# A change to a kernel

A Trainium2 kernel in Tile. Each change is traced through the code before it is run; then its result is given, and at the end why.

## The inputs

From the reference program:

~~~python
kernel_name = 'mk_conv_preact_d2_conv_nchw16_601811'
def setup_inputs(seed: int = 0):
    np.random.seed(seed)
    _w = jnp.asarray
    def _rec_inputs():
        import jax
        import jax.numpy as jnp
        _gk = jax.random.key(seed)
        x = -0.0003929 + 0.9999 * jax.random.normal(jax.random.fold_in(_gk, 1), (16, 16, 256, 256), jnp.float32)
        return x
    x = _rec_inputs()
    def _L0_conv_setup():
        import jax, jax.numpy as jnp
        import numpy as np
        K_SIZE = 3
        PAD = K_SIZE // 2
        def _diag_L(n, k):
            half = k // 2
            d = np.zeros(n, dtype=np.float32)
            d[:half] = 1.0
            d[n - half:] = 1.0
            if 2 * half < k:
                d[half] = 1.0
            return d
        def _circular_pad(w, H, W, k, p):
            w = jnp.roll(jnp.pad(jnp.flip(w, -1), ((0, 0), (0, 0), (0, 0), (0, W - k))), -p, axis=-1)
            w = jnp.roll(jnp.pad(jnp.flip(w, -2), ((0, 0), (0, 0), (0, H - k), (0, 0))), -p, axis=-2)
            return w
        key = jax.random.key(seed)
        kx, kw = jax.random.split(key)
        x = jax.random.normal(kx, (16, 16, 256, 256), dtype=jnp.float32)
        weight = jax.random.normal(kw, (16, 16, 3, 3), dtype=jnp.float32) * (2.0 / (16 * 9)) ** 0.5
        return {'x': x, 'weight': weight}
    _L0_conv_all = _L0_conv_setup()
    _L0_conv_in = {k: v for k, v in _L0_conv_all.items() if k in ('weight', )}
    del _L0_conv_all
    def _L1_conv_setup():
        import jax, jax.numpy as jnp
        import numpy as np
        TWO_PI = 2.0 * np.pi
        def _fftfreq(n, d):
            k = (jnp.arange(n) + n // 2) % n - n // 2
            return k.astype(jnp.float32) / (n * d)
        key = jax.random.key(seed)
        ks = jax.random.split(key, 7)
        B, Cin, Cout, Ny, Nx, M1, M2 = (16, 16, 16, 256, 256, 4, 4)
        scale = 1.0 / (Cin * Cout)
        def crand(k, shape):
            kr, ki = jax.random.split(k)
            return (scale * jax.random.uniform(kr, shape) + 1j * scale * jax.random.uniform(ki, shape)).astype(jnp.complex64)
        x = jax.random.normal(ks[0], (B, Cin, Ny, Nx), dtype=jnp.float32)
        ty = jnp.arange(Ny, dtype=jnp.float32).reshape(1, Ny)
        tx = jnp.arange(Nx, dtype=jnp.float32).reshape(1, Nx)
        weights_pole1 = crand(ks[1], (Cin, Cout, M1))
        weights_pole2 = crand(ks[2], (Cin, Cout, M2))
        weights_residue = crand(ks[3], (Cin, Cout, M1, M2))
        return {'x': x, 'ty': ty, 'tx': tx, 'weights_pole1': weights_pole1, 'weights_pole2': weights_pole2, 'weights_residue': weights_residue}
    _L1_conv_all = _L1_conv_setup()
    _L1_conv_in = {k: v for k, v in _L1_conv_all.items() if k in ('ty', 'tx', 'weights_pole1', 'weights_pole2', 'weights_residue', )}
    del _L1_conv_all
    return {
        "x": x,
        "L0_conv_weight": _L0_conv_in["weight"],
        "L1_conv_ty": _L1_conv_in["ty"],
        "L1_conv_tx": _L1_conv_in["tx"],
        "L1_conv_weights_pole1": _L1_conv_in["weights_pole1"],
        "L1_conv_weights_pole2": _L1_conv_in["weights_pole2"],
        "L1_conv_weights_residue": _L1_conv_in["weights_residue"],
    }
~~~

## The kernel

This version passes the check below. Parts that the changes do not touch are left out, as marked.

~~~python
from contextlib import ExitStack
import numpy as np
import concourse.bass as bass
import concourse.tile as tile
from concourse import mybir
from concourse._compat import with_exitstack
FP = mybir.dt.float32
AF = mybir.ActivationFunctionType
ALU = mybir.AluOpType
AX = mybir.AxisListType
PSUM = bass.MemoryType.PSUM
DRAM = bass.MemoryType.DRAM
B = 16
C = 16
N = 256
P = 128
PI = float(np.pi)
@with_exitstack
def conv_then_laplace_kernel(ctx: ExitStack, tc: tile.TileContext, a: dict, out: bass.AP):
    nc = tc.nc
    x = a["x"]
    cp = ctx.enter_context(tc.tile_pool(name="const", bufs=1))
    dp = ctx.enter_context(tc.tile_pool(name="scratch", bufs=1, space=DRAM))
    def load_consts():
        for t, src in later_loads:
            nc.sync.dma_start(out=t, in_=src)
    later_loads = []
    def const(name, shape, home=cp):
        t = home.tile(shape, FP, name=name, tag=name)
        later_loads.append((t, a[name]))
        return t
    cols = const("cols", [P, 24])
    proj = cp.tile([P, 2, B, 16, 2], FP, name="proj", tag="proj")
    def pitched(name, rows, row, *split):
        t = dp.tile([P, rows * (row + 256) + 1024], FP, name=name, tag=name)
        t = t[:, 0 : rows * (row + 256)].rearrange("p (r n) -> p r n", r=rows)[:, :, 0:row]
        return t.rearrange("p r (i j n) -> p r i j n", i=split[0], j=split[1]) if split else t
    vD = []
    for b in range(B // 4):
        t = dp.tile([P, C, 8 * N + 256], FP, name=f"vD{b}", tag=f"vD{b}")
        vD.append(t[:, :, 0 : 8 * N].rearrange("p c (b h x) -> p c b h x", b=4, h=2))
    aD = pitched("aD", 2 * C, N * B)
    yD = pitched("yD", 2 * C, N * B, 4, 4)
    cD = dp.tile([P, 4, 8, N], FP, name="cD", tag="cD")
    hD = dp.tile([7, 2, 16, C * C * 4], FP, name="hD", tag="hD")
    eD = [dp.tile([n, P, C, 2, P], FP, name=f"eD{n}", tag=f"eD{n}") for n in (2, 1)]
    def omega(o, k, d):
        nc.vector.tensor_scalar(o, k, d, 2.0 * PI, ALU.mult, ALU.mult)
    step = cp.tile([P, 2, 2], FP, name="step", tag="step")
    rd = cp.tile([P, 2], FP, name="rd", tag="rd")
    later_loads.append((step[:, 0], a["ty"][:, 0:2].to_broadcast([P, 2])))
    later_loads.append((step[:, 1], a["tx"][:, 0:2].to_broadcast([P, 2])))
    def inverse_steps():
        nc.vector.tensor_tensor(rd, step[:, :, 1], step[:, :, 0], ALU.subtract)
        nc.vector.tensor_scalar(rd, rd, float(N), None, ALU.mult)
        nc.vector.reciprocal(rd, rd)
    ptab = ExitStack()
    tp = ptab.enter_context(tc.tile_pool(name="tables", bufs=1))
    kmask = const("kmask", [P, C], tp)
    fold2 = const("fold2", [P, 2, 64], tp)
    vmr = tp.tile([P, 2, B, C], FP, name="vmr", tag="vmr")
    tabE = tp.tile([P, C + 1, P], FP, name="tabE", tag="tabE")
    tabO = tp.tile([P, C + 1, P], FP, name="tabO", tag="tabO")
    hB = tp.tile([P, 2, C, P], FP, name="hB", tag="hB")
    coef = [tp.tile([P, C, 4, 4, 2], FP, name=f"coef{j}", tag=f"coef{j}") for j in range(2)]
    later_loads.append((tabE[:, 0], a["trig"][:, 0]))
    later_loads.append((tabO[:, C], a["trig"][:, 1]))
    p1 = ExitStack()
    wp = p1.enter_context(tc.tile_pool(name="conv_w", bufs=1))
    xp = p1.enter_context(tc.tile_pool(name="xt", bufs=5))
    vp = p1.enter_context(tc.tile_pool(name="v_pair", bufs=3))
    fp = p1.enter_context(tc.tile_pool(name="v_far", bufs=2))
    jp = p1.enter_context(tc.tile_pool(name="junk", bufs=1))
    sp = p1.enter_context(tc.tile_pool(name="stats", bufs=2))
    sw = p1.enter_context(tc.tile_pool(name="setup", bufs=1))
    pc = p1.enter_context(tc.tile_pool(name="p_conv", bufs=6, space=PSUM))
    pst = p1.enter_context(tc.tile_pool(name="p_stat", bufs=1, space=PSUM))
    psu = p1.enter_context(tc.tile_pool(name="p_setup", bufs=1, space=PSUM))
    p1.enter_context(tc.manual_schedule())
    PARTS = range(0, 19, 2)
    def load_part(t, b, h, i, j):
        nc.sync.dma_start(
            out=t[:, i:j].rearrange("p (n r) x -> p n (r x)", r=2),
            in_=x[b][:, 8 * h + i // 2 : 8 * h + j // 2, 0 : 2 * (N + 2)],
        )
    def load_x(b, h):
        t = xp.tile([P, 18, N + 2], FP, name="xt", tag="xt")
        for i, j in zip(PARTS, PARTS[1:]):
            load_part(t, b, h, i, j)
        return t
    halves = {0: [load_x(0, 0), load_x(0, 1)]}
    def load1(name, shape, pool=wp):
        t = pool.tile(shape, FP, name=name, tag=name)
        nc.sync.dma_start(out=t, in_=a[name])
        return t
# ... lines 96 to 103 left out
    ones = tp.tile([P, P], FP, name="ones", tag="ones")
    nc.vector.memset(ones, 1.0)
    tiny = wp.tile([P, 8], FP, name="tiny", tag="tiny")
    nc.vector.memset(tiny, 1e-5)
    wsum = wp.tile([P, 2, 4, 32], FP, name="wsum", tag="xe")[:, 0]
    taps = wp.tile([P, 8], FP, name="taps", tag="taps")
    def sum_taps():
        nc.vector.tensor_reduce(wsum[:, 0], wband.rearrange("p h t m -> p m (h t)"), AX.X, ALU.add)
        nc.vector.tensor_scalar(wsum[:, 0], wsum[:, 0], 0.25, None, ALU.mult)
        for c in range(1, 4):
            nc.vector.tensor_copy(wsum[:, c], wsum[:, 0])
        ps = pst.tile([P, 512], FP, name="ps_stat", tag="ps_stat")
        nc.tensor.matmul(
            ps[:, 0:8], lhsT=wsum.rearrange("p c m -> p (c m)"), rhs=own, start=True, stop=True
        )
        nc.vector.tensor_scalar(taps, ps[:, 0:8], 16.0, None, ALU.mult)
    def newton(sd, var, tmp):
        st3 = nc.vector.scalar_tensor_tensor
        nc.vector.reciprocal(tmp, sd)
        st3(tmp, tmp, 0.5, var, ALU.mult, ALU.mult)
        st3(sd, sd, 0.5, tmp, ALU.mult, ALU.add)
    def x_stats(b):
        st = sp.tile([P, C, 6], FP, name="xst", tag="xst")
        def moments(j):
            r0 = 1 + 2 * (j % 8)
            nc.vector.bn_stats(st[:, j, :], halves[b][j // 8][:, r0 : r0 + 2, 1 : N + 1])
# ... lines 130 to 133 left out
        q = sp.tile([P, 80], FP, name="xq", tag="xq")
# ... lines 135 to 139 left out
        each = wp.tile([P, 2, P], FP, name="xe", tag="xe")
        st3 = nc.vector.scalar_tensor_tensor
        def gather():
            nc.vector.bn_aggr(both, st)
            for j in range(2):
                st3(each[:, j], pick, both[:, j : j + 1], pick, ALU.mult, ALU.mult)
        yield 16, gather
        ps = []
        def spread():
            ps.append(pst.tile([P, 512], FP, name="ps_stat", tag="ps_stat"))
            nc.tensor.matmul(
                ps[0][:, 0:N],
                lhsT=ones,
                rhs=each.rearrange("p s k -> p (s k)"),
                start=True,
                stop=True,
            )
        yield 13, spread
        def variances():
            z = ps[0][:, 0:N].rearrange("p (s g m) -> p s g m", s=2, g=8)
            d, dd = (each[:, j].rearrange("p (g m) -> p g m", g=8) for j in range(2))
            nc.vector.tensor_reduce(sm.rearrange("p (s g) -> p s g", s=2), z, AX.X, ALU.add)
            total = mu.unsqueeze(2).to_broadcast([P, 8, 16])
            st3(d, total, -1 / 16, z[:, 0], ALU.mult, ALU.add)
            st3(dd, d, 1.0, d, ALU.mult, ALU.mult)
            nc.vector.tensor_reduce(ss, dd, AX.X, ALU.add)
            st3(ss, ss, 1.0, sm[:, 8:16], ALU.mult, ALU.add)
            st3(var, ss, 1 / 16, tiny, ALU.mult, ALU.add)
        yield 11, variances
        yield 8, lambda: nc.scalar.activation(sd, var, AF.Sqrt)
        wc = sp.tile([P, 2, 3, 32], FP, name="wc", tag="wc")
# ... lines 171 to 188 left out
    sums = tp.tile([P, B, 12], FP, name="sums", tag="sums")
    shift = tp.tile([P, B], FP, name="shift", tag="shift")
    shift2 = tp.tile([P, B], FP, name="shift2", tag="shift2")
    def mirror(g, b, u, pair, hi):
        both, lo = pair[:, :, :, 0], pair[:, :, :, 1]
        nc.vector.scalar_tensor_tensor(
            both, lo, 1.0, hi, ALU.mult, ALU.add, accum_out=sums[:, b, u : u + 1]
        )
        nc.gpsimd.tensor_tensor(lo, lo, hi, ALU.subtract)
        folded.extend((g + 7 + k, b, u, pair, *divmod(k, 2)) for k in range(4))
        squared.append((g + 5, lambda: square(both, 4 + 2 * u, b, bias=shift2[:, b : b + 1])))
        squared.append((g + 7, lambda: square(lo, 5 + 2 * u, b)))
    def square(t, col, b, **by):
        junk = jp.tile([P, 4, N], FP, name="junk", tag="junk")
        nc.scalar.activation(
            junk,
            t.rearrange("p r j x -> p (r j) x"),
            AF.Square,
            accum_out=sums[:, b, col : col + 1],
            **by,
        )
    def conv(g):
        for c in range(4):
            for r in range(4):
# ... lines 213 to 217 left out
                if n == 0 and c == 0:
                    acc[r] = pc.tile([P, 2, N], FP, name="ps_conv", tag="ps_conv")
# ... lines 220 to 228 left out
        for r in (0, 1) if g % 6 == 5 else (2, 3) if g % 6 == 2 else ():
# ... lines 230 to 233 left out
            if r == 0:
                pair = vp.tile([P, 2, 2, 2, N], FP, name="pair", tag="pair")
                acc["v", 0] = pair, pair[:, :, :, 1]
            elif r == 2:
                far = fp.tile([P, 2, 2, N], FP, name="far", tag="far")
# ... lines 239 to 254 left out
    vs = tp.tile([P, 5, B], FP, name="vs", tag="vs")
    vrhs = tp.tile([P, 2, B, C], FP, name="vrhs", tag="vrhs")
    def v_stats(b0, b1, bank):
        bs, nb = slice(b0, b1), b1 - b0
        n = 16.0 * 512
        v2, d, mean, mu, e = (vs[:, j, bs] for j in range(5))
        tt, ts, st = (
            nc.vector.tensor_tensor,
            nc.vector.tensor_scalar,
            nc.vector.scalar_tensor_tensor,
        )
        nc.vector.tensor_reduce(mean, sums[:, bs, 0:4], AX.X, ALU.add)
        nc.vector.tensor_reduce(v2, sums[:, bs, 4:12], AX.X, ALU.add)
        ts(mean, mean, 1 / n, None, ALU.mult)
        tt(d, mean, shift[:, bs], ALU.add)
        tt(d, d, d, ALU.mult)
        st(v2, v2, 0.5 / n, d, ALU.mult, ALU.subtract)
        yield
        ps = bank()[:, 0:nb]
        nc.tensor.matmul(ps, lhsT=g128, rhs=mean, start=True, stop=True)
        yield
        nc.vector.tensor_copy(mu, ps)
        tt(d, mean, mu, ALU.subtract)
        tt(d, d, d, ALU.mult)
        tt(e, v2, d, ALU.add)
        r = vrhs[:, :, bs]
        shape = [P, nb, C]
        for j, z in enumerate((mean, e)):
            tt(
                r[:, j],
                m16.unsqueeze(1).to_broadcast(shape),
                z.unsqueeze(2).to_broadcast(shape),
                ALU.mult,
            )
        yield
        ps = bank()[:, 0 : 2 * nb * C]
        nc.tensor.matmul(
            ps, lhsT=ones, rhs=r.rearrange("p s b c -> p s (b c)"), start=True, stop=True
        )
        yield
        pm, pv = (
            ps[:, nb * C * j : nb * C * (j + 1)].rearrange("p (b c) -> p b c", b=nb)
            for j in range(2)
        )
        var, sd = r[:, 0], r[:, 1]
        ts(var, pv, 1e-5, None, ALU.add)
        nc.scalar.activation(sd, var, AF.Sqrt)
        ts(vmr[:, 1, bs], pm, -4.0, None, ALU.mult)
        yield
        newton(sd, var, vmr[:, 0, bs])
        nc.vector.reciprocal(vmr[:, 0, bs], sd)
    def make_poles():
        pz = sw.tile([P, 6 * 32, 16], FP, name="s_pz", tag="s_h")
# ... lines 308 to 312 left out
        top = sw.tile([P, 2], FP, name="s_top", tag="s_top")
# ... lines 314 to 335 left out
        rows = hD.rearrange("c s a n -> (c s) a n")
# ... lines 337 to 341 left out
    def make_hat(side):
        hatT = wp.tile([P, 6 * N], FP, name="hatT", tag="hatT")
        hatT = hatT[:, 0 : 2 * N].rearrange("p (j e t) -> p j e t", j=2, e=2)
        nc.sync.dma_start(out=hatT, in_=a[f"hatT{side}"])
        om = sw.tile([P, 3], FP, name="s_kcol", tag="s_kcol")
# ... lines 347 to 350 left out
        for half in range(2):
            five = sw.tile([P, 6, n], FP, name="s_h", tag="s_h")
            pr, npi, m, sq, nb = tiles = [five[:, j] for j in range(5)]
            g, b2 = (sw.tile([P, n], FP, name=t, tag=t) for t in ("s_den0", "s_den1"))
# ... lines 355 to 395 left out
            for eo in range(2):
                hv = to[eo].rearrange("p i (m r) -> p i m r", r=2)[:, 8 * half : 8 * half + 8]
                for ri, parts in enumerate(((pr, sq), (npi, nb))):
                    def mm(ps, eo=eo, parts=parts):
                        for j, src in enumerate(parts):
                            nc.tensor.matmul(
                                ps, lhsT=hatT[:, j, eo], rhs=src, start=j == 0, stop=j == 1
                            )
                    def evict(ps, o=hv[:, :, :, ri]):
                        nc.scalar.copy(o, ps.rearrange("p (i m) -> p i m", i=8))
                    jobs.append((mm, evict, left))
            while left[0]:
                yield
    def make_coef():
        rs = sw.tile([P, C, 4, 2], FP, name="s_rs", tag="s_rs")
# ... lines 411 to 413 left out
        u = sw.tile([P, 4, C, 4], FP, name="s_u", tag="s_u")
# ... lines 415 to 428 left out
    def make_c():
        space = wp.tile([P, 6 * N], FP, name="s_space", tag="hatT")
# ... lines 431 to 453 left out
        nm1 = sw.tile([P, 1], FP, name="s_nm1", tag="s_nm1")
# ... lines 455 to 463 left out
        parts = sw.tile([P, 6, 2 * N], FP, name="s_parts", tag="s_h")
        for k0 in range(0, C, 2):
# ... lines 466 to 468 left out
            den = sw.tile([P, 2, N], FP, name="s_cden", tag=f"s_den{at}")
# ... lines 470 to 509 left out
            for i0 in range(0, 4, 2):
                def mm(ps, i0=i0, num=num, w=w):
                    ps = ps.rearrange("p (i n) -> p i n", i=2)
                    for ii in range(2):
                        for odd in range(2):
                            halves_of = num[:, odd].rearrange("p (h n) -> p h n", h=2)
                            for st in range(2):
# ... lines 517 to 523 left out
                                )
                def evict(ps, i0=i0, c4=c4, k0=k0):
                    c = c4[:, i0 : i0 + 2]
                    ps = ps.rearrange("p (i n) -> p i n", i=2)
                    nc.scalar.copy(c, ps)
                    for odd in range(2):
                        rows = slice(64 * odd + 32, 64 * odd + 64)
                        nc.scalar.copy(c[rows, :, 0:N:P], ps[rows, :, P::-P])
                    if i0:
                        nc.sync.dma_start(out=cD[:, :, k0 // 2], in_=c4)
# ... lines 534 to 536 left out
    def chain(*gens):
        for gen in gens:
            yield from gen
# ... lines 540 to 552 left out
    def run_jobs(g, banks):
        for bank in banks:
            if jobs:
                mm, evict, left = jobs.pop(0)
                ps = bank.tile([P, 512], FP, name="ps_setup", tag=tags[bank])
                mm(ps)
                evicted.append((g + 1, lambda ps=ps, evict=evict: evict(ps), left))
        while evicted and evicted[0][0] <= g:
            _, evict, left = evicted.pop(0)
            evict()
            left[0] -= 1
    tags = {psu: "ps_setup", pst: "ps_stat"}
    slots = {11: (psu,), 3: (psu, pst), 19: (psu, pst)}
    early = v_stats(0, B - 4, lambda: pst.tile([P, 512], FP, name="ps_stat", tag="ps_stat"))
    for g in range(24 * B + 3):
        conv(g)
        past = g - 24 * (B - 4)
        if past in (12, 17, 20, 25, 28, 31):
            next(early, None)
        b, n = divmod(g, 24)
        if b + 2 < B and n % 12 > 2:
            h, k = n // 12, n % 12 - 3
            if k == 0:
                halves.setdefault(b + 2, []).append(
                    xp.tile([P, 18, N + 2], FP, name="xt", tag="xt")
                )
            load_part(halves[b + 2][h], b + 2, h, PARTS[k], PARTS[k + 1])
        for b, gen in at_step.get(g, ()):
            going.append([b, gen, next(gen)])
        for it in list(going):
            while it[2] is not None and g >= 24 * it[0] - it[2][0]:
                it[2][1]()
                it[2] = next(it[1], None)
            if it[2] is None:
                going.remove(it)
        run_jobs(g, (psu,) if n in slots and 12 <= past <= 31 else slots.get(n, ()))
        next(tables, None)
    for g in range(24 * B + 3, 48 * B):
        run_jobs(g, (psu, pst))
        if next(tables, "end") == "end" and not jobs and not evicted:
            break
    p1.close()
    p1 = ExitStack()
    def pool(stage, name, bufs=1, **kw):
        return stage.enter_context(tc.tile_pool(name=name, bufs=bufs, reuse_waits="tile", **kw))
# ... lines 598 to 607 left out
    u0 = pool(p1, "u0")
# ... lines 609 to 612 left out
    kp.tile([P, 1024], FP, name="between", tag="between")
    sgn = bp.tile([P, 2], FP, name="sgn", tag="sgn")
    m, n = cols[:, 16:17], cols[:, 17:18]
    def load_v(i, b0, eng=nc.sync):
        s = sp.tile([P, 4, 2, N], FP, name="s", tag="s")
        for j in range(0, 4, 2):
            eng.dma_start(out=s[:, j : j + 2], in_=vD[b0 // 4][:, i, j : j + 2])
        return s.rearrange("p b h x -> p h b x")
    def fold(i, b0, s):
        vf = f1.tile([P, 2, 2, 4, P], FP, name="vf", tag="vf")
# ... lines 623 to 628 left out
        vq = fp.tile([P, 2, 2, 4, 2, 64], FP, name="vq", tag="vq")
        def again(xo, eng):
            lo, hi = vf[:, xo, :, :, 0:64], vf[:, xo, :, :, P - 1 : 63 : -1]
            eng.tensor_tensor(vq[:, xo, :, :, 0], lo, hi, ALU.add)
            eng.tensor_tensor(vq[:, xo, :, :, 1], lo, hi, ALU.subtract)
        again(0, nc.vector)
        nc.vector.tensor_tensor(vf[:, 1], lo, hi, ALU.subtract)
        again(1, nc.gpsimd)
        return vq.rearrange("p e o b h x -> p e o b (h x)")
    def lines(i, b0, vf, t, j):
        for xo in range(2):
            ps = pa.tile([P, 512], FP, name="ps_y", tag="ps_y")
            nc.tensor.matmul(
                ps[:, 0:N],
                lhsT=vf[:, xo, 0, j],
                rhs=tabE[:, 0 : i + 2 : i + 1],
                start=True,
                stop=False,
                skip_group_check=True,
            )
            nc.tensor.matmul(
                ps[:, P : P + N],
                lhsT=vf[:, xo, 1, j],
                rhs=tabO[:, i : C + 1 : C - i],
                start=False,
                stop=True,
                skip_group_check=True,
            )
            nc.scalar.activation(
                t[:, xo, j].rearrange("p l n -> p (l n)"),
                ps[:, 0:384],
                AF.Copy,
                scale=vmr[:, 0, b0 + j, i : i + 1],
            )
    def columns(i, b0, t, spec, psd):
# ... lines 664 to 674 left out
        for j in range(0, 4, 2):
            ps = [px.tile([P, 2, 2, P], FP, name="ps_x", tag="ps_x") for _ in range(2)]
# ... lines 677 to 691 left out
        for j, even, odd in pairs:
            q = kpp.tile([P, 2, P, 2], FP, name="q", tag="q")
            nc.scalar.copy(q, odd)
            qs.append(q)
        for (j, even, odd), q in zip(pairs, qs):
# ... lines 697 to 701 left out
        return pairs, qs
    def first_slots(b0, spec, pairs, qs):
        flat = spec.rearrange("p r f b -> p (r f) b")
        for (j, even, odd), q in zip(pairs, qs):
            bs = slice(b0 + j, b0 + j + 2)
            nc.vector.tensor_copy(flat[:, 0:385:384, bs], even[:, :, 0])
            nc.gpsimd.tensor_tensor(
                flat[:, 256:127:-128, bs],
                q[:, :, 0],
                sgn.unsqueeze(2).to_broadcast([P, 2, 2]),
                ALU.mult,
            )
    def project(i, psd):
        for part in range(2):
            cf = coef[part][:, i].rearrange("p k q s -> p (k q s)")
            cf = cf.unsqueeze(1).to_broadcast([P, B, 32])
            ac = proj[:, part].rearrange("p b m s -> p b (m s)")
            if i == 0:
                nc.vector.tensor_tensor(ac, psd, cf, ALU.mult)
            else:
                pr = prp.tile([P, B, 32], FP, name="pr", tag="pr")
                nc.vector.tensor_tensor(pr, psd, cf, ALU.mult)
                nc.gpsimd.tensor_tensor(ac, ac, pr, ALU.add)
    units = [(i, b0) for i in range(C) for b0 in range(0, B, 4)]
    p2 = ExitStack()
    kp = pool(p2, "m_const", side="right")
    up = {"v": pool(p2, "v", side="right"), "u0": u0}
    p2k = kp.tile([P, 32, 2], FP, name="p2k", tag="p2k")
    nc.sync.dma_start(out=p2k, in_=a["pole2_k"])
    omg = kp.tile([P, 33, 4], FP, name="kgrp", tag="kgrp")
    nc.sync.dma_start(out=omg, in_=a["kgrp"])
    mcol = kp.tile([P, 11], FP, name="mcol", tag="mcol")
# ... lines 734 to 738 left out
    prU = kp.tile([P, 4, 32], FP, name="prU", tag="prU")
    pims = kp.tile([P, 32], FP, name="pims", tag="pims")
    def first_constants():
        omega(omg, omg, rd[:, 1:2])
        nc.vector.tensor_scalar(pims, p2k[:, :, 1], sset, None, ALU.mult)
        nc.vector.tensor_tensor(prU[:, 0], p2k[:, :, 0], p2k[:, :, 0], ALU.mult)
        nc.vector.tensor_scalar(prU[:, 1], p2k[:, :, 0], m0, -1.0, ALU.mult, ALU.mult)
        nc.vector.tensor_scalar(prU[:, 2], p2k[:, :, 0], m1, -1.0, ALU.mult, ALU.mult)
    def weights(g):
        shape = [P, 32, 4]
        u = up["u" if g else "u0"].tile([P, 3, 32, 4], FP, name="u", tag="u")
        w, den, e = (u[:, j] for j in range(3))
        pr2, pre, pim = (prU[:, j].unsqueeze(2).to_broadcast(shape) for j in range(3))
        nc.vector.tensor_tensor(
            w,
            omg[:, g].unsqueeze(1).to_broadcast(shape),
            pims.unsqueeze(2).to_broadcast(shape),
            ALU.subtract,
        )
        nc.vector.tensor_tensor(den, w, w, ALU.mult)
        nc.vector.tensor_tensor(den, den, pr2, ALU.add)
        yield
        nc.vector.reciprocal(den, den)
        nc.vector.scalar_tensor_tensor(e, w, m1, pre, ALU.mult, ALU.add)
        nc.vector.scalar_tensor_tensor(w, w, nm0, pim, ALU.mult, ALU.add)
        yield
        v = up["v"].tile([P, 32, 2, 4], FP, name="v", tag="v")
        nc.vector.tensor_tensor(v[:, :, 0], e, den, ALU.mult)
        nc.vector.tensor_tensor(v[:, :, 1], w, den, ALU.mult)
        if g == 0:
            yield
        wt = wp.tile([P, 4, 8, 32], FP, name="w", tag="w")
        v2 = v.rearrange("p a r s -> p a (r s)")
        w4 = wt.rearrange("p a k (i m) -> p (a k) i m", i=4)
        if g == 0:
            for i in range(4):
                nc.scalar.activation(w4[:, :, i], v2, AF.Copy, scale=m4[:, i : i + 1])
            return wt
        full = [P, 32, 4, 8]
        nc.gpsimd.tensor_tensor(
            w4,
            v2.unsqueeze(2).to_broadcast(full),
            m4.unsqueeze(1).unsqueeze(3).to_broadcast(full),
            ALU.mult,
        )
        return wt
    loaded = {u: load_v(*units[u], nc.sync if u else nc.gpsimd) for u in range(3)}
    vq = fold(*units[0], loaded.pop(0))
    nc.vector.memset(sgn[:, 0:1], -1.0)
    nc.vector.memset(sgn[:, 1:2], 1.0)
    rest = v_stats(B - 4, B, lambda: pa.tile([P, 512], FP, name="ps_y", tag="ps_y"))
    last, first_weights = None, weights(0)
    for u in range(len(units) + 1):
        at = units[u] if u < len(units) else None
        if at is not None:
            now = vq
            t = lp.tile([P, 2, 4, 3, P], FP, name="t", tag="t")
            if u + 1 < len(units):
                vq = fold(*units[u + 1], loaded.pop(u + 1))
                if u + 3 < len(units):
                    loaded[u + 3] = load_v(*units[u + 3])
                if u < 2:
                    next(rest)
            for j in range(2):
                lines(*at, now, t, j)
        if last is not None:
            i, b0 = last[:2]
            if b0 == 0:
                spec = (a0, a1)[i % 2].tile([P, 2, N, B], FP, name="spec", tag="spec")
                psd = pd.tile([P, B, 32], FP, name="psd", tag="psd")
            done = columns(*last, spec, psd)
        if at is not None:
            for j in range(2, 4):
                lines(*at, now, t, j)
                if u < 2:
                    next(rest, None)
        if u == len(units) - 4:
            first_constants()
        if len(units) - 4 < u < len(units):
            next(first_weights)
        if last is not None:
            first_slots(b0, spec, *done)
            if b0 == B - 4:
                project(i, psd)
                (nc.sync if i + 1 < C else nc.scalar).dma_start(
                    out=aD[:, 2 * i : 2 * i + 2], in_=spec.rearrange("p r f b -> p r (f b)")
                )
        last = (*at, t) if at is not None else None
    p1.close()
    ptab.close()
    yp = pool(p2, "yt", 3)
    g0 = pool(p2, "sg0")
    a0 = pool(p2, "abd0")
    wp = pool(p2, "w", 2)
    ep = pool(p2, "exps")
    up["u"] = pool(p2, "u")
    a1 = pool(p2, "abd2")
    tp = pool(p2, "ct")
    a2 = pool(p2, "abd3")
    g1 = pool(p2, "sg1")
    pg = pool(p2, "p_s", 4, space=PSUM)
    pm = pool(p2, "p_mix", 4, space=PSUM)
    def new_sg(g):
        return (g0, g1)[g % 2].tile([P, N, 2 * C], FP, name="sg", tag="sg")
    pair = a0.tile([P, 4, 4, 2, 16, B], FP, name="abd01", tag="abd01")
    abd = [pair[:, :, :, j] for j in range(2)] + [
        z.tile([P, 4, 4, 16, B], FP, name=f"abd{j}", tag=f"abd{j}") for j, z in ((2, a1), (3, a2))
    ]
    ct = tp.tile([P, 4, 8, N], FP, name="ct", tag="ct")
    nc.sync.dma_start(out=ct, in_=cD)
    def next_step(steps, w):
        try:
            next(steps)
        except StopIteration as e:
            return e.value
        return w
    def at_once(steps):
        while True:
            try:
                next(steps)
            except StopIteration as e:
                return e.value
    def sums(n, w):
        ps = [pg.tile([P, 2, N], FP, name="ps_s", tag="ps_s") for _ in range(2)]
        for q in range(2):
            for iq in range(4):
                for odd in range(2):
                    rows = slice(64 * odd, 64 * odd + 64)
                    nc.tensor.matmul(
                        ps[odd][32 * iq : 32 * iq + 32, q],
                        lhsT=w[rows, iq, 2 * n + q],
                        rhs=ct[rows, iq, 2 * n + q],
                        start=True,
                        stop=True,
                    )
        return ps
    swap = [p ^ 4 for p in range(32)]
    def spread(n, *pairs, odds=(0, 1)):
        for odd in odds:
            for to, src in pairs:
                k = 4 * n + 2 * odd
                nc.scalar.activation(to[..., k : k + 2], src[odd], AF.Copy, scale=nsgn)
            for to, src in pairs:
                k = 4 * n + 2 * (1 - odd)
                nc.vector.stream_shuffle(to[..., C + k : C + k + 2], src[1 - odd], swap)
    def first_sums():
        nc.gpsimd.memset(pair, 0.0)
        wt, w128 = at_once(first_weights), at_once(weights(32))
        load(0, 1)
        steps, w1 = weights(1), None
        nc.vector.tensor_tensor(accs, proj[:, :, :, :, 0], proj[:, :, :, :, 1], ALU.add)
        sg = new_sg(0)
        other = up["u"].tile([P, 2, 2 * C], FP, name="other", tag="other")
        for h, w in enumerate((wt, w128)):
            for n in range(4):
                fy = slice(P * h, P * h + P)
                ps = sums(n, w)
                spread(
                    n,
                    (sg[:, fy], [z[:, :, fy].rearrange("p q n -> p n q") for z in ps]),
                    (other[:, 1 - h], [z[:, :, P * (1 - h)] for z in ps]),
                )
                if 4 * h + n in (3, 4, 5):
                    w1 = next_step(steps, w1)
        for h in range(2):
            o, d = sg[:, P * h], other[:, h]
            nc.vector.tensor_tensor(d, d, o, ALU.subtract)
            nc.vector.scalar_tensor_tensor(o, d, fixrow, o, ALU.mult, ALU.add)
        for jq in range(2, 4):
            nc.gpsimd.memset(abd[jq], 0.0)
            load(0, jq)
        return sg, w1
    jmat = ep.tile([P, 3, P], FP, name="jmat", tag="s_ex")
    nc.sync.dma_start(out=jmat, in_=a["jmat"])
    def finish_projections():
        o2 = cp.tile([P, B, 2, 16], FP, name="o2", tag="proj")
        for ro in range(2):
            ps = pm.tile([P, B, 16], FP, name="ps_o", tag="ps_mix")
            nc.tensor.matmul(ps, lhsT=jmat[:, 0], rhs=accs[:, ro], start=True, stop=False)
            nc.tensor.matmul(ps, lhsT=jmat[:, 2 - ro], rhs=accs[:, 1 - ro], start=False, stop=True)
            nc.vector.tensor_copy(o2[:, :, ro], ps)
        return o2
    def load(g, jq, rows=range(4)):
        if jq == 0:
            return
        for s in rows:
            src = aD[4 * g + s].rearrange("r (c h n) -> r c h n", c=4, h=4)
            if jq == 1:
                nc.sync.dma_start(
                    out=pair[s::4, s].rearrange("r c h j b -> r c (h j b)"),
                    in_=src[:, :, 0:2].rearrange("r c h n -> r c (h n)"),
                )
            else:
                nc.sync.dma_start(
                    out=abd[jq][s::4, s].rearrange("r c j b -> r c (j b)"), in_=src[:, :, jq]
                )
    def mix(n, sg, yt):
        ps = pm.tile([P, 4, 2, 4, B], FP, name="ps_mix", tag="ps_mix")
        jq = n // 4
        for j in range(4):
            cc, jj = divmod(4 * (n % 4) + j, 8)
            for t in range(2):
                f = 128 * t + 64 * cc + 16 * jq + 2 * jj
                nc.tensor.matmul(
                    ps[64 * t : 64 * t + 64, j],
                    lhsT=sg[:, f : f + 2].rearrange("p f m -> p (f m)"),
                    rhs=abd[jq][:, :, 2 * t + cc, 2 * jj : 2 * jj + 2].rearrange(
                        "p s j b -> p j s b"
                    ),
                    start=True,
                    stop=True,
                )
        j0 = 4 * (n % 4)
        return yt[:, :, :, j0 : j0 + 4], ps.rearrange("p j o s b -> p o (s b) j")
    def store(g, jq, yt):
        for c in range(4):
            nc.sync.dma_start(
                out=yD[4 * g : 4 * g + 4, :, c, jq].rearrange("s k n -> k s n"),
                in_=yt[32 * c : 32 * c + 32, c % 2].rearrange("p (s b) j -> p s (b j)", s=4),
            )
# ... lines 959 to 961 left out
        at = yD[0]
# ... lines 963 to 974 left out
    def make_exps(which):
        pl = ep.tile([P, C, 2], FP, name="s_pl", tag="s_pl")
        nc.sync.dma_start(out=pl, in_=a[f"pole_e{which + 1}"])
        t = ep.tile([P, N], FP, name="s_t", tag="s_t")
        nc.sync.dma_start(out=t, in_=a[("ty", "tx")[which]].to_broadcast([P, N]))
        most, least = (cols[:, j : j + 1] for j in ((8, 10), (11, 18))[which])
        sign, phase, turns = (cols[:, 2 + 3 * which + j : 3 + 3 * which + j] for j in range(3))
        pim = ep.tile([P, C], FP, name="s_pim", tag="s_pim")
        for _ in range(4):
            yield
        nc.gpsimd.tensor_scalar(pim, pl[:, :, 1], sign, None, ALU.mult)
        for q in range(8):
            th = ep.tile([P, 2, N], FP, name="s_th", tag="s_th")
            rn = ep.tile([P, N], FP, name="s_rn", tag="s_rn")
            tmp = ep.tile([P, N], FP, name="s_tmp", tag="s_tmp")
            ex = ep.tile([P, 2, N], FP, name="s_ex", tag="s_ex")
            for j in range(2):
                i = 2 * q + j
                nc.gpsimd.tensor_scalar(th[:, j], t, pim[:, i : i + 1], None, ALU.mult)
            magic = 1.5 * 2.0**23
            c1 = 6.28125
            c2 = float(np.float32(1.93500518798828125e-3))
            c3 = 2 * np.pi - c1 - c2
            for j in range(2):
                z = th[:, j]
                nc.gpsimd.tensor_scalar(rn, z, 1.0 / (2 * PI), turns, ALU.mult, ALU.add)
                nc.gpsimd.tensor_scalar(rn, rn, magic, magic, ALU.add, ALU.subtract)
                for c in (c1, c2, c3):
                    nc.gpsimd.tensor_scalar(tmp, rn, float(c), None, ALU.mult)
                    nc.gpsimd.tensor_tensor(z, z, tmp, ALU.subtract)
                yield
            nc.gpsimd.tensor_scalar(th, th, most, least, ALU.min, ALU.max)
            for j in range(2):
                i = 2 * q + j
                nc.scalar.activation(ex[:, j], t, AF.Exp, scale=pl[:, i, 0:1])
            yield True
            yield
            nc.scalar.activation(th, th, AF.Sin, bias=phase)
            yield True
            nc.gpsimd.tensor_tensor(th, th, ex, ALU.mult)
            for op, eo in ((ALU.add, 0), (ALU.subtract, 1)):
                nc.gpsimd.tensor_tensor(
                    ex[:, :, eo * P : eo * P + P], th[:, :, 0:P], th[:, :, N - 1 : P - 1 : -1], op
                )
            yield
            for o in range(2 - which):
                nc.sync.dma_start(
                    out=eD[which][o, :, 2 * q : 2 * q + 2].rearrange("p i e t -> p i (e t)"),
                    in_=ex,
                )
            yield
    p2.enter_context(tc.manual_schedule())
    accs = yp.tile([P, 2, B, 16], FP, name="accs", tag="yt")
    ahead, wt = first_sums()
# ... lines 1029 to 1031 left out
    for g in range(32):
        sg, w_now = ahead, wt
        if g == 0:
            steps = weights(2)
            next(steps)
        ahead = new_sg(g + 1) if g < 31 else None
        for n in range(4):
            if ahead is not None and n % 2 == 0:
                banks = [sums(n + j, w_now) for j in range(2)]
            evict = banks[n % 2] if ahead is not None else []
            yt = yp.tile([P, 2, 4 * B, 16], FP, name="yt", tag="yt")
            for m in range(4):
                if evict and m < 2:
                    spread(n, (ahead, [z.rearrange("p q n -> p n q") for z in evict]), odds=(m,))
                o, src = mix(4 * n + m, sg, yt)
                (nc.vector.tensor_copy if m >= (2 if late else 3) else nc.scalar.copy)(o, src)
            if n == 1 and g < 31:
                load(g + 1, n)
            store(g, n, yt)
            if n != 1 and g < 31:
                load(g + 1, n)
            if n == 1 and unmix is not None:
                next(unmix, None)
            if n == 3:
                steps = weights(g + 3) if g < 29 else iter(())
            wt = next_step(steps, None) or wt
            late = g and next(exps, None)
        if g == 30:
            unmix = unmix_first()
            next(unmix)
    for _ in exps:
        pass
# ... lines 1064 to 1072 left out
    hp = pool(p3, "pl", 3)
    up = pool(p3, "ud", 2)
    eyp = pool(p3, "ey", 2)
    hsp = pool(p3, "hl", 2)
# ... lines 1077 to 1079 left out
    et = ep.tile([P, C, 2, P], FP, name="et", tag="et")
    turned = eD[0].rearrange("o p k e t -> (o p) k e t")
    inv = kp.tile([P, 5, P], FP, name="inv", tag="inv")
    nc.gpsimd.dma_start(out=inv, in_=a["inv"])
    cx, sx, nsx, cosY, sinY = (inv[:, j] for j in range(5))
    kap = cols[:, 19:20]
    p3.enter_context(tc.manual_schedule())
    def new_yk(k):
        return [(y0, y1)[k % 2].tile([P, 2, 8, B, 16], FP, name="yk", tag="yk") for _ in range(2)]
    def load_images(yk, b0, rows, eng):
        at = slice(16 * b0, 16 * b0 + 64)
        for r in range(2):
            eng.dma_start(
                out=yk[r][rows].rearrange("p h c b j -> p (h c) (b j)")[:, :, at],
                in_=yD[rows, C * r].rearrange("p c h n -> p (c h) n")[:, :, at],
            )
    def load_tables(k, eng=nc.gpsimd):
        eng.dma_start(out=et[:, k], in_=eD[1][0, :, k])
        ey = eyp.tile([P, 4, 2, P], FP, name="ey", tag="ey")
        for j in range(4):
            eng.dma_start(out=ey[:, j], in_=turned[P - 32 * j : 2 * P - 32 * j, k])
        return ey
    def at(k):
        return k // 4 * 4 + k % 2 * 2 + k // 2 % 2
    def load_quarter(k, n, yk):
        r, h = divmod(n, 2)
        nc.sync.dma_start(
            out=yk[r][:, h].rearrange("p c b j -> p (c b j)"),
            in_=yD[:, C * r + at(k), 2 * h : 2 * h + 2].rearrange("p c h n -> p (c h n)"),
        )
    def load_v(k, b0):
        vl = vp.tile([P, 4, 2, N], FP, name="vl", tag="vl")
        for j in range(0, 4, 2):
            nc.sync.dma_start(out=vl[:, j : j + 2], in_=vD[b0 // 4][:, k, j : j + 2])
        return vl
    def combine(b0, yk, step=4):
        u = up.tile([P, 4, 4, P], FP, name="u", tag="ud")
        for j in range(0, 4, step):
            combine_images(yk, slice(b0 + j, b0 + j + step), u[:, j : j + step])
        return u
# ... lines 1120 to 1135 left out
    def transient_x(k, b0):
        ps_h = [pf.tile([P, 2, N], FP, name="ps_h", tag="ps_f") for _ in range(4)]
# ... lines 1138 to 1148 left out
        hs = hsp.tile([P, 8, N], FP, name="hs", tag="hs")
# ... lines 1150 to 1152 left out
    def along_x(u):
        ps = pp.tile([P, 4, P], FP, name="ps_p", tag="ps_p")
        for n, (at, tab) in enumerate(((0, cx), (3, sx), (1, nsx), (2, cx))):
            nc.tensor.matmul(ps[:, at], lhsT=u[:, n], rhs=tab, start=True, stop=True)
        pt = hp.tile([P, 2, N], FP, name="pt", tag="pt")
        nc.scalar.copy(pt, ps.rearrange("p (e n) x -> p e (n x)", e=2))
        return pt
    def transient(ey, hs):
        ps = pf.tile([P, 2, N], FP, name="ps_f", tag="ps_f")
        for e in range(2):
            nc.tensor.matmul(
                ps[:, e], lhsT=ey[:, e], rhs=hs, start=e == 0, stop=False, skip_group_check=True
            )
        return ps
    def along_y(ey, hs, pt, r, ps=None):
# ... lines 1168 to 1172 left out
        else:
            ps = pf.tile([P, 2, N], FP, name="ps_f", tag="ps_f")
# ... lines 1175 to 1177 left out
        q = qp.tile([P, 2, P], FP, name="q", tag="q")
# ... lines 1179 to 1181 left out
    def put_out(k, b0, r, vl):
        nc.vector.scalar_tensor_tensor(r, vl, 0.5, r, ALU.mult, ALU.add)
        ol = op.tile([P, 4, 2, N], FP, name="ol", tag="ol")
        nc.vector.tensor_tensor(ol[:, :, 0], r[:, :, 0], r[:, :, 1], ALU.add)
        nc.vector.tensor_tensor(ol[:, :, 1], r[:, :, 0], r[:, :, 1], ALU.subtract)
        for j in range(0, 4, 2):
            nc.sync.dma_start(out=out[k, b0 // 4, :, j : j + 2], in_=ol[:, j : j + 2])
    units = [(k, b0) for k in range(C) for b0 in range(0, B, 4)]
# ... lines 1190 to 1197 left out
    def load_ahead(n):
        nonlocal y_next
        k, quarter = n // 4 + 1, n % 4
        if k < C:
            if quarter == 0:
                y_next = new_yk(k)
            load_quarter(k, quarter, y_next)
    y_next = None
    load_ahead(0)
    last = None
    for n, (k, b0) in enumerate(units):
# ... lines 1209 to 1223 left out
        r = rp.tile([P, 4, 2, N], FP, name="r", tag="r")
# ... lines 1225 to 1312 left out
    same = p[:, None] // 2 == p[None] // 2
# ... lines 1314 to 1322 left out
    rows = 64 * np.arange(2)[:, None, None] + 2 * np.arange(33) - 1 + np.arange(2)[:, None]
    rows = np.concatenate([np.pad(rows, ((0, 0), (0, 0), (1, 0))), np.pad(N - 1 - rows, ((0, 0), (0, 0), (0, 1)))])
# ... lines 1325 to 1336 left out
    def pairs(z):
        z = np.ascontiguousarray(z)
        return z.view(np.float32).reshape(z.shape + (2,))
    p1, p2, rs = (
        pairs(np.asarray(z))
        for z in (L1_conv_weights_pole1, L1_conv_weights_pole2, L1_conv_weights_residue)
    )
# ... lines 1344 to 1354 left out
def kernel(**inputs):
# ... lines 1356 to 1359 left out
    for name, v in {**_laid_out(**inputs), **_constants()}.items():
        arrays[f"in_{name}"] = v
        args[name] = nc.dram_tensor(f"in_{name}", v.shape, mybir.dt.from_np(v.dtype), kind="ExternalInput").ap()
    out = nc.dram_tensor("out_y", (C, B // 4, P, 4, 2, N), FP, kind="ExternalOutput").ap()
# ... lines 1364 to 1369 left out
~~~

## The check

Each version is built for the chip and then run in the instruction-level simulator with its race detector on. The run must end, and the outputs must be finite and agree with the reference within bounds. A version can fail by a data race, a semaphore race, a deadlock, NaN or inf, wrong values, a read of memory that it has not written, or a refusal by the build. The simulator fills memory that was never written with NaN and refuses most reads of bytes that still belong to an earlier tile. Tile gives a tile its slot at its first write; tiles of one tag take their slots in the order in which the code first writes them, while other ready work may be reordered; a deadlock over slots is found when the kernel is built.

## Change 1, to the kernel above

~~~diff
--- before.py
+++ after.py
@@ -605,7 +605,7 @@
     kpp = pool(p1, "sines", 3)
     prp = pool(p1, "prod", 2)
     bp = pool(p1, "b_const")
-    u0 = pool(p1, "u0")
+    u0 = pool(p1, "u0", 2)
     pa = pool(p1, "p_y", 3, space=PSUM)
     px = pool(p1, "p_x", 4, space=PSUM)
     pd = pool(p1, "p_d", space=PSUM)
@@ -746,7 +746,7 @@
         nc.vector.tensor_scalar(prU[:, 2], p2k[:, :, 0], m1, -1.0, ALU.mult, ALU.mult)
     def weights(g):
         shape = [P, 32, 4]
-        u = up["u" if g else "u0"].tile([P, 3, 32, 4], FP, name="u", tag="u")
+        u = up["u" if g % 32 else "u0"].tile([P, 3, 32, 4], FP, name="u", tag="u")
         w, den, e = (u[:, j] for j in range(3))
         pr2, pre, pim = (prU[:, j].unsqueeze(2).to_broadcast(shape) for j in range(3))
         nc.vector.tensor_tensor(
@@ -762,6 +762,8 @@
         nc.vector.scalar_tensor_tensor(e, w, m1, pre, ALU.mult, ALU.add)
         nc.vector.scalar_tensor_tensor(w, w, nm0, pim, ALU.mult, ALU.add)
         yield
+        if g == 32:
+            yield
         v = up["v"].tile([P, 32, 2, 4], FP, name="v", tag="v")
         nc.vector.tensor_tensor(v[:, :, 0], e, den, ALU.mult)
         nc.vector.tensor_tensor(v[:, :, 1], w, den, ALU.mult)
@@ -770,7 +772,7 @@
         wt = wp.tile([P, 4, 8, 32], FP, name="w", tag="w")
         v2 = v.rearrange("p a r s -> p a (r s)")
         w4 = wt.rearrange("p a k (i m) -> p (a k) i m", i=4)
-        if g == 0:
+        if g % 32 == 0:
             for i in range(4):
                 nc.scalar.activation(w4[:, :, i], v2, AF.Copy, scale=m4[:, i : i + 1])
             return wt
@@ -787,7 +789,7 @@
     nc.vector.memset(sgn[:, 0:1], -1.0)
     nc.vector.memset(sgn[:, 1:2], 1.0)
     rest = v_stats(B - 4, B, lambda: pa.tile([P, 512], FP, name="ps_y", tag="ps_y"))
-    last, first_weights = None, weights(0)
+    last, first_weights = None, [weights(0), weights(32)]
     for u in range(len(units) + 1):
         at = units[u] if u < len(units) else None
         if at is not None:
@@ -812,16 +814,18 @@
                 lines(*at, now, t, j)
                 if u < 2:
                     next(rest, None)
-        if u == len(units) - 4:
+        if u == len(units) - 7:
             first_constants()
-        if len(units) - 4 < u < len(units):
-            next(first_weights)
+        if len(units) - 7 < u < len(units):
+            next(first_weights[(u - len(units)) // 3 + 2])
         if last is not None:
             first_slots(b0, spec, *done)
             if b0 == B - 4:
                 project(i, psd)
+                rows = slice(0, P if i + 1 < C else 16)
                 (nc.sync if i + 1 < C else nc.scalar).dma_start(
-                    out=aD[:, 2 * i : 2 * i + 2], in_=spec.rearrange("p r f b -> p r (f b)")
+                    out=aD[rows, 2 * i : 2 * i + 2],
+                    in_=spec[rows].rearrange("p r f b -> p r (f b)"),
                 )
         last = (*at, t) if at is not None else None
     p1.close()
@@ -839,7 +843,7 @@
     pg = pool(p2, "p_s", 4, space=PSUM)
     pm = pool(p2, "p_mix", 4, space=PSUM)
     def new_sg(g):
-        return (g0, g1)[g % 2].tile([P, N, 2 * C], FP, name="sg", tag="sg")
+        return (g0, g1)[g % 2].tile([P, N + 1 - g % 2, 2 * C], FP, name="sg", tag="sg")[:, 0 : N + (g == 0)]
     pair = a0.tile([P, 4, 4, 2, 16, B], FP, name="abd01", tag="abd01")
     abd = [pair[:, :, :, j] for j in range(2)] + [
         z.tile([P, 4, 4, 16, B], FP, name=f"abd{j}", tag=f"abd{j}") for j, z in ((2, a1), (3, a2))
@@ -858,16 +862,17 @@
                 next(steps)
             except StopIteration as e:
                 return e.value
-    def sums(n, w):
+    def sums(n, w, turned=False):
         ps = [pg.tile([P, 2, N], FP, name="ps_s", tag="ps_s") for _ in range(2)]
         for q in range(2):
             for iq in range(4):
                 for odd in range(2):
                     rows = slice(64 * odd, 64 * odd + 64)
+                    c = ct[rows, iq, 2 * n + q].rearrange("p (h n) -> p h n", h=2)
                     nc.tensor.matmul(
-                        ps[odd][32 * iq : 32 * iq + 32, q],
+                        ps[odd][32 * iq : 32 * iq + 32, q].rearrange("p (h n) -> p h n", h=2),
                         lhsT=w[rows, iq, 2 * n + q],
-                        rhs=ct[rows, iq, 2 * n + q],
+                        rhs=c[:, ::-1] if turned else c,
                         start=True,
                         stop=True,
                     )
@@ -883,31 +888,29 @@
                 nc.vector.stream_shuffle(to[..., C + k : C + k + 2], src[1 - odd], swap)
     def first_sums():
         nc.gpsimd.memset(pair, 0.0)
-        wt, w128 = at_once(first_weights), at_once(weights(32))
+        wt, w128 = (at_once(steps) for steps in first_weights)
         load(0, 1)
-        steps, w1 = weights(1), None
-        nc.vector.tensor_tensor(accs, proj[:, :, :, :, 0], proj[:, :, :, :, 1], ALU.add)
+        nc.gpsimd.memset(abd[2], 0.0)
+        load(0, 2)
+        nc.sync.dma_start(
+            out=aD[16:P, 2 * C - 2 : 2 * C], in_=spec[16:P].rearrange("p r f b -> p r (f b)")
+        )
+        nc.gpsimd.tensor_tensor(accs, proj[:, :, :, :, 0], proj[:, :, :, :, 1], ALU.add)
         sg = new_sg(0)
         other = up["u"].tile([P, 2, 2 * C], FP, name="other", tag="other")
         for h, w in enumerate((wt, w128)):
             for n in range(4):
-                fy = slice(P * h, P * h + P)
-                ps = sums(n, w)
+                ps = sums(n, w, h == 1)
+                fy = slice(P * h, P * h + P + 1)
                 spread(
-                    n,
-                    (sg[:, fy], [z[:, :, fy].rearrange("p q n -> p n q") for z in ps]),
-                    (other[:, 1 - h], [z[:, :, P * (1 - h)] for z in ps]),
+                    n, (sg[:, fy], [z[:, :, 0 : P + 1].rearrange("p q n -> p n q") for z in ps])
                 )
-                if 4 * h + n in (3, 4, 5):
-                    w1 = next_step(steps, w1)
+            nc.scalar.copy(other[:, 1 - h], sg[:, P * (1 + h)])
         for h in range(2):
             o, d = sg[:, P * h], other[:, h]
             nc.vector.tensor_tensor(d, d, o, ALU.subtract)
             nc.vector.scalar_tensor_tensor(o, d, fixrow, o, ALU.mult, ALU.add)
-        for jq in range(2, 4):
-            nc.gpsimd.memset(abd[jq], 0.0)
-            load(0, jq)
-        return sg, w1
+        return sg
     jmat = ep.tile([P, 3, P], FP, name="jmat", tag="s_ex")
     nc.sync.dma_start(out=jmat, in_=a["jmat"])
     def finish_projections():
@@ -1025,29 +1028,39 @@
             yield
     p2.enter_context(tc.manual_schedule())
     accs = yp.tile([P, 2, B, 16], FP, name="accs", tag="yt")
-    ahead, wt = first_sums()
+    ahead, wt = first_sums(), None
     o2 = finish_projections()
     unmix = None
     exps, late = chain(make_exps(0), make_exps(1)), None
     for g in range(32):
         sg, w_now = ahead, wt
         if g == 0:
+            w_now = at_once(weights(1))
+            nc.gpsimd.memset(abd[3], 0.0)
             steps = weights(2)
             next(steps)
         ahead = new_sg(g + 1) if g < 31 else None
         for n in range(4):
-            if ahead is not None and n % 2 == 0:
-                banks = [sums(n + j, w_now) for j in range(2)]
-            evict = banks[n % 2] if ahead is not None else []
+            if g == 0:
+                sets = ((), (0,), (1,), (2, 3))[n]
+            else:
+                sets = (n,) if ahead is not None else ()
+            if g == 0:
+                banks = {j: sums(j, w_now) for j in sets}
+            elif sets and n % 2 == 0:
+                banks = {j: sums(j, w_now) for j in (n, n + 1)}
+            evict = [banks[j] for j in sets]
             yt = yp.tile([P, 2, 4 * B, 16], FP, name="yt", tag="yt")
             for m in range(4):
-                if evict and m < 2:
-                    spread(n, (ahead, [z.rearrange("p q n -> p n q") for z in evict]), odds=(m,))
+                for j, ps in zip(sets, evict) if m < 2 else ():
+                    spread(j, (ahead, [z.rearrange("p q n -> p n q") for z in ps]), odds=(m,))
                 o, src = mix(4 * n + m, sg, yt)
                 (nc.vector.tensor_copy if m >= (2 if late else 3) else nc.scalar.copy)(o, src)
             if n == 1 and g < 31:
                 load(g + 1, n)
             store(g, n, yt)
+            if g == 0 and n == 0:
+                load(0, 3)
             if n != 1 and g < 31:
                 load(g + 1, n)
             if n == 1 and unmix is not None:
~~~

### Trace

1. The hunks in order.
- Pool `u0`: one slot to two, +1536 B per partition.
- `weights`: g=32 also takes `u0`, gets one more yield before `v`, and builds `w` on ScalarE.
- The unit loop: `first_constants` at u=57; steps at u=58..63.
- Last `spec` store: only rows 0..15 on the scalar queue; rows 16..127 move to sync inside `first_sums`.
- `new_sg`: even tiles have 257 rows, +128 B.
- `sums`: the `turned` view of `ct`.
- `first_sums`: new order, `other` by copy, `accs` on GpSimd.
- Main loop: `weights(1)` and abd[3] enter at g=0; the `sets` bookkeeping changes.

2. Stepping. There are 64 units. For u=58,59,60, `(u-64)//3+2` is 0; for 61,62,63 it is 1. `weights(0)` gets three nexts: after `den`, after `e`/`w`, after `v`. `weights(32)` gets three: after `den`, after `e`/`w`, at the new yield. Its `v` is therefore not yet allocated. In `first_sums`, `at_once` finishes 0 (ScalarE reads `v`) and then 32 writes `v`. The single `v` slot is freed before its second owner. `first_constants` at 57 precedes every use.

3. Do both early `u` tiles live together? No: `weights(0)` last reads its `u` at u=60 and `weights(32)` first writes its own at u=61; `u0` has two slots in any case. But `u`(32) is read by the two `v` multiplies after `p1.close()`. Could a new tile take the bytes first? Releases depend on all accessors, so a later owner must wait; the danger is a later owner ahead of the reader in code order. `u0` is opened last of the SBUF pools of that stage. Its visible contents, with 3 `s`, 2 `t`, 2 `vq` slots supposed, put it near byte 202000. New pools from the left: const 4256, yt to 28832, sg0 to 61728, abd01 to 94496, w to 102688, exps to 110048, u and other to 111840, abd2 to 128224, ct to 160992, abd3 to 177376, sg1 to 210144. That puts `u0` under sg1, first written in g=0 at n=1, after the reads. No cycle appears here.

4. The same question for `spec` of i=15: it is read by the sync DMA after `memset(pair)`, the `ct` load, `load(0, 1)`, abd[2] and `load(0, 2)`. If it lay under one of those, the sync queue could wait for itself. Its pool declaration is in the left-out lines, so its address cannot be formed. abd[3], sg(0), sg(1) and `accs` are all first written after the DMA. This stays an open risk, not a finding.

5. Space in the second stage: left side 210144 B; right side p2k 256, kgrp 544, mcol 64, prU 512, pims 128, v 1024 = 2528. Total 212672 against about 212,800. It fits with about 150 B, if the left-out lines 734 to 738 only load and slice `mcol` (11 columns). In the first stage growth is 1536 B and the total cannot be formed.

6. The split store. Rows 0..15 go out on scalar, 16..127 on sync. `load(g, …)` reads `aD[4 * g + s]`: g=0 rows 0..3, g=3 rows 12..15, g=4 rows 16..19. Together the writes cover all 128 rows, and the first reader of row 16 is `load(4, 1)`, traced after the sync store, so Tile orders it by semaphore. Source and destination are both [112, 2, 4096], stepping partitions only in dim 0.

7. `turned`. `c[:, ::-1]` has steps [-128,2],[1,128] in the free dimensions; the output is [128,2],[1,128], inside one bank. PSUM columns 0..127 hold frequencies 128..255 and column 128 holds frequency 0. For h=1, sg[128:257] gets 128..255 and then 0. For h=0, sg[0:129] gets 0..128. Before, `other[1]` was w(0) at column 128 and `other[0]` was w(128) at column 0. Now `other[:, 1-h]` copies sg[128] after h=0, and sg[256] after h=1: the same values. All four n have filled the 32 columns by then, both halves by ScalarE and by shuffle. h=1 overwrites sg[128] after that copy, a WAR that Tile orders. Every row of `sg` read by `mix` (f up to 255) is written.

8. Bank flags. Each `sums` matmul has start and stop true. `first_mm` clears bits, not data, as the Trainium skill's PSUM page says, so q=0 results survive q=1. The two row tiles (odd 0, 1) write different banks. `pg` has 4 slots; at g=0, n=3 uses sums(2) and sums(3), four banks, after n=2's pair is evicted. No matmul waits for an eviction behind it.

9. Main loop. g=0: sets are (), (0,), (1,), (2,3); each j is spread for both odds at m=0 and 1. sg(1) is complete before g=1. g=1, n=0: banks {0,1}; n=1 takes banks[1]; likewise 2 and 3. g=31: sets empty and `elif` false. Is w2 ready? A next before the loop, yield at n=0, return at n=1; n=2 gives None and keeps it; n=3 starts weights(3). g=1 uses w2. g=30 uses w31.

10. `w` slots: w0, w128, then w1 takes w0's slot after the h=0 matmuls, w2 takes w128's at g=0, n=1, after the h=1 matmuls; w3 takes w1's at g=1, n=1, after sums(3) of g=0. The `u` slot passes from w1 to w2 after w1's multiplies. No cycle.

11. abd[3]: memset before the n loop, `load(0, 3)` after store at n=0, read by `mix` at n=3, then `load(1, 3)`. abd[2]: memset and load precede mix n=2. `pair` is loaded by jq=1 for both halves. Nothing is read unwritten.

12. `accs` on GpSimd: all operands SBUF, fp32, three free dims, legal. The dropped `steps`/`w1` are not used elsewhere. `rows` at the outer level is not read by a printed closure, because `load` and `sums` have their own.

13. Weighing. Values, slots, banks and loads agree. The riskiest access is the read of `spec[16:P]` after `p1.close()`; release on all accessors and the late first writes of abd[3] and sg close it, except for an unseen address. That leaves a deadlock, or a refusal for space, as the remaining ways to fail. The forecast is a pass.

Verdict before the run: it passes the check (chance of passing: 66 in 100).

### Result

The version passed the check. It also gave the right result on a Trainium2 chip.

## Why change 1 passed

A near version deadlocked:

~~~text
DeadlockException: Deadlock detected!
Tile u_15074 (needed by I-15075, InstTensorTensor from kernel.py::752) is waiting for a slot of tag 'u' (without tag= or offset=, a tile's tag is its name) of pool 'u' (bufs=1); all of that tag's slots are held by u_15069.
If the tiles on a line above must be live at the same time, raise bufs= for their tag or give some of them another tag.
  line 1378, in kernel: with tile.TileContext(nc) as tc:
~~~

From that version to this one:

~~~diff
--- before.py
+++ after.py
@@ -1036,11 +1036,10 @@
         sg, w_now = ahead, wt
         if g == 0:
+            w_now = at_once(weights(1))
+            nc.gpsimd.memset(abd[3], 0.0)
             steps = weights(2)
             next(steps)
         ahead = new_sg(g + 1) if g < 31 else None
         for n in range(4):
-            if g == 0 and n == 0:
-                w_now = at_once(weights(1))
-                nc.gpsimd.memset(abd[3], 0.0)
             if g == 0:
                 sets = ((), (0,), (1,), (2, 3))[n]
~~~

The tightest place is pool `u`: `up["u"] = pool(p2, "u")` has one slot for tag `u`, and every `weights(g)` with `g % 32` nonzero takes it. In this version `w_now = at_once(weights(1))` stands before `steps = weights(2)` and `next(steps)`. All reads of the first `u`, up to the two multiplies into `v`, are therefore traced before the second `u` is first written, and the slot can pass on.

The near version started `weights(2)` first. Its `next(steps)` wrote `w` and `den` in `u` and stopped at the first yield, with the reads of `e`, `w` and `den` still to come. Then `at_once(weights(1))` asked for the same slot. The message fits: `u_15074` waits for tag `u` of pool `u` (bufs=1), held by `u_15069`. That these are the tiles of `weights(1)` and `weights(2)` is likely; the message does not name the generators.

The rule, tiles of one tag take slots in the order of their first writes, follows from the check's stated rules, and the message fits it. In the kernel before the change, `first_sums` finished `weights(1)` through `next_step(steps, w1)` at `4 * h + n` of 3, 4 and 5, before `weights(2)` began.

The near version got no program, so no chip run exists for it. This version was also right on the chip.

The trace in hindsight. The forecast was right. Step 10 decided it: "The `u` slot passes from w1 to w2 after w1's multiplies", which is the order that the near version broke. It took one line and did not quote the two statements that fix the order, and step 13 named the `spec[16:P]` read as riskiest instead. Step 3's place for `u0` rested on supposed slot counts, step 4 on left-out pool declarations, and step 5 on left-out lines for `mcol`. The pass settles that the build accepts the space and finds no slot cycle through the late `spec` store.

To carry over. When a change moves or splits generator-driven work that takes tiles from a tag with one slot, list the first write and last read of each tile in the order the code issues them, and check that each generator's last read comes before the next one's first write.
